# A change to a kernel

A Trainium2 kernel in raw Bass. Each change is traced through the code before it is run; then its result is given, and at the end why.

## The inputs

The reference program's inputs, by name, type and shape:

~~~text
x: float32 [16, 64, 256]
ctx_768: float32 [16, 1024, 192]
L0_xattn_Wq: float32 [256, 256]
L0_xattn_bq: float32 [256]
L0_xattn_Wk: float32 [256, 192]
L0_xattn_bk: float32 [256]
L0_xattn_Wv: float32 [256, 192]
L0_xattn_bv: float32 [256]
L0_attn_w_qkv: float32 [256, 768]
L0_attn_ln_w: float32 [256]
L0_attn_w_proj: float32 [256, 256]
L0_ffn_gate_w: float32 [8, 256]
L0_ffn_w1: float32 [8, 256, 704]
L0_ffn_w2: float32 [8, 704, 256]
L0_ffn_w3: float32 [8, 256, 704]
L0_ffn_sw1: float32 [256, 384]
L0_ffn_sw2: float32 [384, 256]
L0_ffn_sw3: float32 [256, 384]
L1_xattn_Wq: float32 [256, 256]
L1_xattn_bq: float32 [256]
L1_xattn_Wkv: float32 [512, 192]
L1_xattn_bkv: float32 [512]
L1_xattn_Wo: float32 [256, 256]
L1_xattn_bo: float32 [256]
L1_attn_attention_mask: int32 [4, 512]
L1_attn_ln_attn_g: float32 [256]
L1_attn_ln_attn_b: float32 [256]
L1_attn_Wq: float32 [256, 256]
L1_attn_bq: float32 [256]
L1_attn_Wk: float32 [256, 256]
L1_attn_bk: float32 [256]
L1_attn_Wv: float32 [256, 256]
L1_attn_bv: float32 [256]
L1_attn_ln_conv_g: float32 [256]
L1_attn_ln_conv_b: float32 [256]
L1_attn_conv_w: float32 [256, 64, 4]
L1_attn_conv_b: float32 [256]
L1_attn_ln_boom_g: float32 [256]
L1_attn_ln_boom_b: float32 [256]
L1_attn_Wb: float32 [1024, 256]
L1_attn_bb: float32 [1024]
L1_attn_Wu: float32 [256, 1024]
L1_attn_bu: float32 [256]
L1_ffn_router_W: float32 [256, 8]
L1_ffn_router_b: float32 [8]
L1_ffn_W1: float32 [8, 256, 1024]
L1_ffn_b1: float32 [8, 1024]
L1_ffn_W2: float32 [8, 1024, 256]
L1_ffn_b2: float32 [8, 256]
L2_xattn_Wq: float32 [256, 512]
L2_xattn_Wk: float32 [192, 512]
L2_xattn_Wv: float32 [192, 512]
L2_xattn_Wo: float32 [512, 256]
L2_xattn_bo: float32 [256]
L2_attn_theta_log: float32 [128]
L2_attn_nu_log: float32 [128]
L2_attn_gamma_log: float32 [128]
L2_attn_B_re: float32 [128, 256]
L2_attn_B_im: float32 [128, 256]
L2_attn_C_re: float32 [256, 128]
L2_attn_C_im: float32 [256, 128]
L2_attn_D: float32 [256]
L2_ffn_Wg: float32 [256, 8]
L2_ffn_bg: float32 [8]
L2_ffn_W1: float32 [8, 256, 1024]
L2_ffn_W2: float32 [8, 256, 1024]
L2_ffn_W3: float32 [8, 1024, 256]
L3_xattn_Wq: float32 [256, 512]
L3_xattn_Wk: float32 [192, 512]
L3_xattn_Wv: float32 [192, 512]
L3_xattn_Wo: float32 [512, 256]
L3_xattn_bo: float32 [256]
L3_attn_in_proj_w: float32 [256, 1024]
L3_attn_conv_w: float32 [512, 1, 3]
L3_attn_conv_b: float32 [512]
L3_attn_x_proj_w: float32 [512, 544]
L3_attn_dt_proj_w: float32 [512, 512]
L3_attn_dt_proj_b: float32 [512]
L3_attn_out_proj_w: float32 [512, 256]
L3_attn_A_log: float32 [512, 16]
L3_attn_D_param: float32 [512]
L3_ffn_k0: bool [512, 1024]
L3_ffn_k1: bool [1024, 1024]
L3_ffn_k2: bool [1024, 256]
L3_ffn_s0: float32 []
L3_ffn_s1: float32 []
L3_ffn_s2: float32 []
~~~

## The kernel

This version passes the check below. Parts that the changes do not touch are left out, as marked.

~~~python
import concourse.bass as bass
from concourse import mybir
from contextlib import ExitStack
F32 = mybir.dt.float32
F32R = mybir.dt.float32r
U8 = mybir.dt.uint8
I32 = mybir.dt.int32
ALU = mybir.AluOpType
ACT = mybir.ActivationFunctionType
AX = mybir.AxisListType
P = 128
B, S, D = 16, 64, 256
# ... lines 13 to 15 left out
SK, CC = 1024, 192
C1 = CC - P
KT = SK // P
HALF = 512
# ... lines 20 to 23 left out
class Chip:
    SEMS = 36
    def __init__(self, nc):
# ... lines 27 to 43 left out
        self.last_expert = [nc.alloc_semaphore(f"last_expert_{n}") for n in ("rows_out", "rows_spread", "marked", "made", "added")]
# ... lines 45 to 107 left out
    def tile(self, dve, j):
        n = self.n
        if self.ahead and j == NT - 1:
            return
        dve.bn_stats(self.raw[:, j, :], self.src[:, j, :]).then_inc(self.measured, 1)
        dve.wait_ge(self.measured, 2 * j + 1)
        dve.bn_aggr(n.mv[:, j, :], self.raw[:, j, :]).then_inc(self.measured, 1)
# ... lines 115 to 292 left out
class FirstKeys:
    UNITS = 6
    def __init__(self, chip, sb, w):
        self.ct0, self.ct1 = sb(P, SK), sb(P, SK)
        self.Wk0, self.Wv0, self.Wkv1, self.bk = sb(P, D), sb(P, D), sb(P, D), sb(P, DC)
        self.kT, self.v = sb(P, DC, SK), sb(P, KT, D)
        q = "L1_xattn_"
        self.loads = [(self.ct0[:, :], w["ctxT"][0, 0:P])] + [(self.ct1[g * C1:g * C1 + C1, :], w["ctxT"][0, P:CC]) for g in range(2)] + [
            (self.Wk0[:, :], w[q + "Wk"][0:P]), (self.Wkv1[0:C1, :], w[q + "Wk"][P:CC]),
            (self.Wv0[:, :], w[q + "Wv"][0:P]), (self.Wkv1[C1:P, :], w[q + "Wv"][P:CC]), (self.bk[:, :], w[q + "bk"])]
        self.filled, self.ready = chip.first_kv_filled, chip.first_kv_ready
    def products(self, pe, banks, units):
        for n in units:
            j, values, keys = n // 2, banks[n], banks[n + 1]
            pe.matmul(keys, self.Wkv1[0:C1, tile(j // 2)], self.ct1[0:C1, halves(j % 2)], start=True, stop=False)
            for t in range(2):
                pe.matmul(values[:, t * D:(t + 1) * D], self.ct1[C1:P, tile(2 * j + t)], self.Wkv1[C1:P, :],
                          start=(t == 0), stop=False)
            for t in range(2):
                ins = pe.matmul(values[:, t * D:(t + 1) * D], self.ct0[:, tile(2 * j + t)], self.Wv0[:, :],
                                start=False, stop=(t == 1))
            ins.then_inc(self.filled, 1)
            pe.matmul(keys, self.Wk0[:, tile(j // 2)], self.ct0[:, halves(j % 2)], start=False, stop=True
# ... lines 316 to 346 left out
class Features:
    def __init__(self, first, both, dve_copied, act_copied):
        self.first, self.both, self.dve_copied, self.act_copied = first, both, dve_copied, act_copied
    def wait(self, eng, h):
# ... lines 351 to 353 left out
        elif h and self.both:
            eng.wait_ge(self.dve_copied, 1)
            eng.wait_ge(self.act_copied, 1)
        elif h:
            eng.wait_ge(self.act_copied, DC)
def normed_jobs(chip, src, keep, dst, ident, jobs, loads=(), gain=None, twice=False, sets=(), setup=None, early=None,
# ... lines 360 to 368 left out
        by_scalar, by_vector, both, nbanks = LATE_BY_SCALAR, LATE_BY_VECTOR, True, nbanks + DC
    elif first:
        by_scalar, by_vector = (), tuple(range(first, NT))
    with Stage(chip) as st:
# ... lines 373 to 382 left out
        def turn_tiles(pe, tiles):
            for j in tiles:
                if j in by_scalar:
                    pe.wait_ge(act_normed, by_scalar.index(j) + 1)
                elif j in by_vector:
# ... lines 388 to 437 left out
        def _(dve):
# ... lines 439 to 442 left out
            elif first:
# ... lines 444 to 483 left out
        def _(act):
# ... lines 485 to 518 left out
            elif statistics:
# ... lines 520 to 649 left out
def halves(h):
    return slice(h * HALF, (h + 1) * HALF)
# ... lines 652 to 712 left out
def lru(chip, X, xn, xnT, ident, w, front, ahead):
# ... lines 714 to 716 left out
    with ExitStack() as es:
# ... lines 718 to 728 left out
        def recurrence(st, turned, banks, features, act_steps, statistics, next_norm):
            driven, steps, scanned, turned_early, parts_in, read_out, added = st.sems(7)
# ... lines 731 to 736 left out
            def on_pe(pe):
# ... lines 738 to 775 left out
                pe.wait_ge(added, 5)
            def on_dve(dve):
# ... lines 778 to 806 left out
                for j in range(NT):
                    dve.wait_ge(read_out, j + 1)
                    dve.tensor_tensor(X[:, j, :], X[:, j, :], out[j][:, 0:D], ALU.add).then_inc(added, 1)
                    dve.wait_ge(added, j + 1)
# ... lines 811 to 827 left out
def front_views(chip, *shapes):
    views, at = [], 0
    for shape in shapes:
# ... lines 831 to 836 left out
        elif len(shape) == 3:
# ... lines 838 to 846 left out
def tile(j):
    return slice(j * P, (j + 1) * P)
# ... lines 849 to 985 left out
def conv_pool_mlp(chip, X, xn, xnT, ident, w, front, ahead):
# ... lines 987 to 990 left out
    with ExitStack() as es:
# ... lines 992 to 1037 left out
        def pooled(st, turned, banks, features, act_steps, statistics, next_norm):
# ... lines 1039 to 1042 left out
            projected, evicted, queries_pooled, keyed, keys_pooled, valued, added = st.sems(7)
# ... lines 1044 to 1080 left out
            def on_dve(dve):
# ... lines 1082 to 1099 left out
                def by_values(j):
# ... lines 1101 to 1103 left out
                    if j >= 2:
                        dve.wait_ge(added, j - 1)
# ... lines 1106 to 1108 left out
                    dve.tensor_tensor(H[:, j, :], H[:, j, :], t_sb[j % 2][:, :], ALU.add).then_inc(added, 1)
                    dve.wait_ge(added, j + 1)
# ... lines 1111 to 1172 left out
        self.both = self.all_by_expert[:, :, :].rearrange("p e j -> p j e")
# ... lines 1174 to 1241 left out
def routed_experts(chip, X, xn, xnT, ident, logits, K, tables, width, gated, loads_of, ahead, shared=None, step=None, first_kv=None):
# ... lines 1243 to 1248 left out
    RING = 4
    with ExitStack() as es:
# ... lines 1251 to 1283 left out
        with Stage(chip) as st:
# ... lines 1285 to 1303 left out
            steps, ranked, numbered, placed, tabled, shifted, exp_done = st.sems(7)
# ... lines 1305 to 1308 left out
            (padded, turned, taken_ready, up_filled, silu_done, hid_ready, down_filled, given_ready,
             rest_filled, rest_done, first_added, added, earlier_written, all_written) = st.sems(14)
# ... lines 1311 to 1406 left out
            def _(pe):
# ... lines 1408 to 1490 left out
                else:
                    pe.wait_ge(added, 2)
# ... lines 1493 to 1495 left out
            def _(act):
# ... lines 1497 to 1508 left out
                choice.exponent(act).then_inc(exp_done, 1)
# ... lines 1510 to 1554 left out
            def _(dve):
# ... lines 1556 to 1591 left out
                dve.wait_ge(exp_done, 1)
# ... lines 1593 to 1619 left out
                def measure(j):
                    dve.wait_ge(*landed(j))
                    dve.scalar_tensor_tensor(out=X[:, j, :], in0=back[:, j, :], scalar=scale[:, 0, j:j + 1],
                                             in1=X[:, j, :], op0=ALU.mult, op1=ALU.add).then_inc(added, 1)
                    dve.wait_ge(added, j + 1)
# ... lines 1625 to 1683 left out
def capacity_experts(chip, X, xn, xnT, ident, w, front, ahead):
# ... lines 1685 to 1691 left out
    RING = 4
    with ExitStack() as es:
# ... lines 1694 to 1734 left out
        with Stage(chip) as st:
# ... lines 1736 to 1751 left out
            (turned, taken_ready, up_filled, silu_done, hid_ready, down_filled, out_ready, turned_back, given_ready,
             added, steps, ranked, numbered, placed, found, shifted, exp_done) = st.sems(17)
# ... lines 1754 to 1900 left out
            def _(act):
# ... lines 1902 to 1912 left out
                choice.exponent(act).then_inc(exp_done, 1)
# ... lines 1914 to 1931 left out
            def _(dve):
# ... lines 1933 to 1938 left out
                def add_early(j):
                    dve.wait_ge(chip.slots_gathered_early[j // 4], 64)
                    dve.scalar_tensor_tensor(out=X[:, j, :], in0=back_early[:, j, :], scalar=scale[:, 1, j:j + 1],
                                             in1=X[:, j, :], op0=ALU.mult, op1=ALU.add).then_inc(added, 1)
# ... lines 1943 to 1946 left out
                def add_gathered(j):
                    dve.wait_ge(*landed(j))
                    dve.wait_ge(added, j + 1)
                    dve.scalar_tensor_tensor(out=X[:, j, :], in0=back[:, j, :], scalar=kept_scale[:, j:j + 1],
                                             in1=X[:, j, :], op0=ALU.mult, op1=ALU.add).then_inc(added, 1)
                def measure(j):
                    dve.wait_ge(added, NT + j + 1)
# ... lines 1954 to 1981 left out
                dve.wait_ge(exp_done, 1)
# ... lines 1983 to 2008 left out
def one_head_xattn(chip, X, xn, xnT, ident, w, front, ahead):
    nc = chip.nc
    PAIRS, RING = NT, 4
    TURNED, PARTS = 4, 6
    with ExitStack() as es:
        sb = buffers(chip, es)
        ctx = [[sb(P, KT, CC) for _ in range(2)] for _ in range(RING)]
        ct0, ct1 = [[sb(P, SK) for _ in range(2)] for _ in range(RING)], [[sb(P, HALF) for _ in range(2)] for _ in range(RING)]
        q0, q1, of_bias = sb(P, T), sb(P, T), sb(P, PAIRS)
        weights = QueryWeights(chip, sb, front)
        out0, out1 = sb(P, D), sb(C1 + 1, D)
        def load_keys(sync, p):
            for x in range(2):
                b, r = 2 * p + x, p % RING
                sync.dma_start(ct0[r][x][:, :], w["ctxT"][b, 0:P]).then_inc(chip.keys_in[r], 16)
                for h in range(2):
                    sync.dma_start(ct1[r][x][h * C1:h * C1 + C1, :], w["ctxT"][b, P:CC, halves(h)]
# ... lines 2026 to 2029 left out
        def load_first(sync):
            chip.load_far(sync, [(out0[:, :], w["Wv"][0:P]), (out1[0:C1, :], w["Wv"][P:CC]), (out1[C1:C1 + 1, :], w["bv"])])
# ... lines 2032 to 2056 left out
        with Stage(chip) as st:
# ... lines 2058 to 2060 left out
            m0, m1 = st.sbuf(P, P), st.sbuf(C1 + 1, P)
# ... lines 2062 to 2065 left out
            acc_o, acc_m0, acc_m1 = acc_m[:, 0:CC], acc_m[:, D:D + P], acc_m[0:C1, D + P:D + 2 * P]
            acc_y = st.psum(P, HALF)
            (ones_ready, scored, max_ready, shift_ready, exp_done, turned, turned_copied, mixed_filled, inverse_ready,
             mixed_ready, mixed_turned, mixed_copied, y_filled, added, keys_turned, keys_by_act, keys_by_dve, rest_ready) = st.sems(18)
# ... lines 2070 to 2085 left out
            rest = [st.sbuf(P, 4, 2 * C1) for _ in range(2)]
            def keys_part(u):
                r, x, part = TURNED % RING, u // 3, u % 3
                return ct1[r][x][:, :] if part == 2 else ct0[r][x][:, halves(part)]
# ... lines 2090 to 2096 left out
            def _(pe):
# ... lines 2098 to 2114 left out
                def scores(p):
# ... lines 2116 to 2121 left out
                    if p >= 2:
                        pe.wait_ge(exp_done, p - 1)
                    for h in range(2):
                        for x in range(2):
                            b, to = 2 * p + x, slice(x * S, x * S + S)
                            pe.matmul(s[to, halves(h)], q0[:, b * S:b * S + S], ct0[r][x][:, halves(h)],
                                      start=True, stop=False)
                    for h in range(2):
                        for x in range(2):
                            b, to, at = 2 * p + x, slice(x * S, x * S + S), slice(h * C1, h * C1 + C1)
                            ins = pe.matmul(s[to, halves(h)], q1[at, b * S:b * S + S], ct1[r][x][at, :],
# ... lines 2133 to 2138 left out
                def turn(p):
                    pe.wait_ge(exp_done, p + 1)
# ... lines 2141 to 2145 left out
                def output(p):
# ... lines 2147 to 2149 left out
                    if p:
                        pe.wait_ge(added, p)
                    pe.matmul(acc_y[:, 0:D], m0[:, :], out0[:, :], start=True, stop=False)
                    pe.matmul(acc_y[:, 0:D], m1[:, :], out1[:, :], start=False, stop=True).then_inc(y_filled, 1)
                def mix(p):
                    r = p % RING
                    pe.wait_ge(chip.context_in[r], 32 * (p // RING) + 32)
                    pe.wait_ge(turned_copied, p + 1)
                    if p:
                        pe.wait_ge(mixed_copied, p)
                    for k in range(KT):
                        for x in range(2):
                            to = slice(x * S, x * S + S)
                            ins = pe.matmul(acc_o[to, :], probsT[p % 2][:, k, to], ctx[r][x][:, k, :],
                                            start=(k == 0), stop=(k == KT - 1))
                    ins.then_inc(mixed_filled, 1)
                for i in range(PAIRS + 3):
                    if i < PAIRS:
                        scores(i)
                    if i == PAIRS + 2:
                        pe.wait_ge(exp_done, PAIRS - 1)
# ... lines 2171 to 2177 left out
                    if 2 <= i <= PAIRS + 1:
                        mix(i - 2)
# ... lines 2180 to 2190 left out
            def _(act):
                chip.phases.sines(act)
                def exponent(p):
# ... lines 2194 to 2196 left out
                    act.activation(probs[p % 2][:, :], acc_s[p % 2][:, :], ACT.Exp, bias=shift[:, p:p + 1],
                                   accum_out=total[:, p:p + 1]).then_inc(exp_done, 1)
                def keep_mixed(p):
# ... lines 2200 to 2203 left out
                    act.copy(m1[0:C1, :], acc_m1).then_inc(mixed_copied, 1)
# ... lines 2205 to 2215 left out
            def _(dve):
# ... lines 2217 to 2236 left out
                def add(p):
                    dve.wait_ge(y_filled, p + 1)
                    dve.tensor_tensor(X[:, p, :], X[:, p, :], acc_y[:, 0:D], ALU.add).then_inc(added, 1)
                    dve.wait_ge(added, p + 1)
                    statistics.tile(dve, p)
                dve.memset(m1[C1:C1 + 1, :], 1.0).then_inc(ones_ready, 1)
                for i in range(PAIRS + 3):
# ... lines 2244 to 2251 left out
                    if 2 <= i <= PAIRS + 1:
                        dve.wait_ge(exp_done, i - 1)
# ... lines 2254 to 2343 left out
def attend_eight(chip, X, xn, xnT, q0, q1, Wv0, Wv1, Wo, bias, first, first_scores, w, ident, ahead):
# ... lines 2345 to 2349 left out
    with Stage(chip) as st:
        ct0, ct1, ctx = [first[0], st.sbuf(P, SK)], [first[1], st.sbuf(P, HALF)], [first[2], st.sbuf(P, KT, CC)]
# ... lines 2352 to 2364 left out
        (scored, part_most, most_ready, most_turned, top_ready, top_spread, spread_copied, shifted, exp_done, adding,
         partial_ready, summed, inverse_ready, mixed, mixed_copied, values_filled, values_ready, y_filled, added,
# ... lines 2367 to 2374 left out
        def _(sync):
            st.clear_other_set(sync)
            chip.load_far(sync, ahead)
            for b in range(1, B):
# ... lines 2379 to 2381 left out
                sync.dma_start(ct0[x][:, :], w["ctxT"][b, 0:P]).then_inc(keys_in[x], 16)
                for h in range(2):
                    sync.dma_start(ct1[x][h * C1:h * C1 + C1, :], w["ctxT"][b, P:CC, halves(h)]
# ... lines 2385 to 2390 left out
        def _(pool):
# ... lines 2392 to 2394 left out
            for p in range(PAIRS):
                t = probsT[p % 2]
                for n in range(2):
                    pool.wait_ge(exp_done, 2 * p + n + 1)
# ... lines 2399 to 2412 left out
        def _(pe):
            def scores(p):
# ... lines 2415 to 2417 left out
                elif y == 0:
                    pe.wait_ge(keys_in[x], 48 * ((b - 1) // 2) + 48)
                for n in range(2):
                    pe.wait_ge(shifted, 2 * p - 1 + n)
                    for i in range(2):
                        for h in range(2):
                            at, k = slice(h * C1, h * C1 + C1), 2 * n + i
                            pe.matmul(acc_s[:, 4 * n + 2 * h + i, :], ct1[x][at, tile(k)],
# ... lines 2426 to 2428 left out
                for n in range(KT):
                    ins = pe.matmul(acc_s[:, n, :], ct0[x][:, tile(key_tile(n))], q0[:, b, 4 * y:4 * y + 4, :],
# ... lines 2431 to 2445 left out
            def mix_wide(p, following):
# ... lines 2447 to 2449 left out
                elif y == 0:
# ... lines 2451 to 2453 left out
                for n in range(KT):
                    if n % 4 == 0:
                        pe.wait_ge(exp_done, 2 * p + n // 4 + 1)
# ... lines 2457 to 2462 left out
            def mix_rest(p):
                x, y = p // 2 % 2, p % 2
                for n in range(KT):
                    for s in range(2):
                        ins = pe.matmul(acc_m[s * C1:s * C1 + C1, 2 * P:3 * P], ctx[x][:, key_tile(n), P:CC],
# ... lines 2468 to 2482 left out
            def project_values_narrow(g):
                pe.wait_ge(mixed_copied, 4 * g + 4)
                if g:
                    pe.wait_ge(added, g)
                for i in range(HEADS // 2):
                    for s in range(2):
                        pe.matmul(acc_v[s * C1:s * C1 + C1, i, :], Wv0[:, i, s * C1:s * C1 + C1],
# ... lines 2490 to 2495 left out
            def project_out(g):
                pe.wait_ge(values_ready, g + 1)
                for i in range(HEADS // 2):
                    ins = pe.matmul(acc_y, values[:, i, :], Wo[:, i, :], start=(i == 0), stop=(i == HEADS // 2 - 1))
                ins.then_inc(y_filled, 1)
            for p in range(PAIRS + 3):
# ... lines 2502 to 2505 left out
                elif p < PAIRS:
                    scores(p)
                if p >= 6 and p % 4 == 2:
                    project_out((p - 6) // 4)
# ... lines 2510 to 2526 left out
        def _(act):
# ... lines 2528 to 2532 left out
            def exponent(p, n):
                t = probsT[p % 2][:, 4 * n:4 * n + 4, :]
                act.wait_ge(shifted, 2 * p + n + 1)
                act.activation(t, t, ACT.Exp).then_inc(exp_done, 1)
# ... lines 2537 to 2545 left out
            for p in range(PAIRS + 1):
                if p == 0:
                    act.sem_inc(spread_copied, 1)
                elif p < PAIRS:
# ... lines 2550 to 2562 left out
        def _(dve):
# ... lines 2564 to 2589 left out
            def add(g):
# ... lines 2591 to 2593 left out
                dve.tensor_tensor(X[:, g, :], X[:, g, :], acc_y, ALU.add).then_inc(added, 1)
                dve.wait_ge(added, g + 1)
                statistics.tile(dve, g)
            for p in range(PAIRS + 3):
# ... lines 2598 to 2602 left out
                elif p < PAIRS:
# ... lines 2604 to 2614 left out
class FirstScores:
    SCORES_AT, FIND_AT, TURN_AT, TOP_AT, SPREAD_AT, SHIFT_AT, FREE_AT = 14, 15, 16, 17, 18, 19, 22
    def __init__(self, chip, sb, ident, ct0, ct1, q0, q1):
        self.chip, self.ident, self.ct0, self.ct1, self.q0, self.q1 = chip, ident, ct0, ct1, q0, q1
# ... lines 2619 to 2630 left out
        self.before = [None] * 6 + [0, 1, 2, 3, None, None, 4, 5]
# ... lines 2632 to 2643 left out
    def score(self, pe, wait_written):
# ... lines 2645 to 2647 left out
        for n in range(KT):
            pe.matmul(self.acc_s[:, n, :], self.ct0[:, tile(n // 2 % 2 * 4 + n // 4 * 2 + n % 2)], self.q0[:, 0, 0:4, :],
                      start=(n % 2 == 0), stop=False)
        for n in range(2):
            for i in range(2):
                for h in range(2):
                    at = slice(h * C1, h * C1 + C1)
                    ins = pe.matmul(self.acc_s[:, 4 * n + 2 * h + i, :], self.ct1[at, tile(2 * n + i)], self.q1[at, 0, 0:4, :],
# ... lines 2656 to 2691 left out
def eight_head_xattn(chip, X, xn, xnT, ident, w, Wq, ahead):
# ... lines 2693 to 2695 left out
    with ExitStack() as es:
# ... lines 2697 to 2699 left out
        ct0, ct1, ctx = sb(P, SK), sb(P, HALF), sb(P, KT, CC)
        first_scores = FirstScores(chip, sb, ident, ct0, ct1, q0, q1)
        def first_batch(sync):
            sync.dma_start(ct0[:, :], w["ctxT"][0, 0:P]).then_inc(chip.first_keys_in, 16)
            for h in range(2):
                sync.dma_start(ct1[h * C1:h * C1 + C1, :], w["ctxT"][0, P:CC, halves(h)]).then_inc(chip.first_keys_in, 16)
# ... lines 2706 to 2745 left out
        attend_eight(chip, X, xn, xnT, q0, q1, Wv0, Wv1, Wo, bias, (ct0, ct1, ctx), first_scores, w, ident, ahead)
# ... lines 2747 to 2749 left out
def sixteen_head_xattn(chip, X, xn, xnT, ident, w, front, ahead):
    nc = chip.nc
    HEADS, DH = 16, 16
    QUADS, STEPS = B * 2, B * 4
    PER_BATCH = 4
    MORE = STEPS - FirstKeys.UNITS // 2
    UNITS = 4
    HT = KT // 2
    with ExitStack() as es:
# ... lines 2759 to 2761 left out
        kv = chip.first_kv
        Wk0, Wv0, Wkv1, bk = kv.Wk0, kv.Wv0, kv.Wkv1, kv.bk
# ... lines 2764 to 2766 left out
        def second_batch(sync):
            sync.dma_start(second_ct0[:, :], w["ctxT"][1, 0:P]).then_inc(chip.first_keys_in, 16)
            for g in range(2):
                sync.dma_start(second_ct1[g * C1:g * C1 + C1, :], w["ctxT"][1, P:CC]).then_inc(chip.first_keys_in, 16)
            chip.first_keys += 3
        def shifts(dve, chain):
            for m in range(DC):
                chain.link(dve.tensor_scalar(shift[:, m, :], side[:, :], bq[:, m:m + 1], None, ALU.mult))
        jobs = []
        for h in range(2):
            for m in range(DC):
                def write(eng, acc, m=m, h=h):
                    src = acc.rearrange("p (b s) -> p b s", s=S)
                    for t in range(2):
                        dst = a[:, 8 * h:8 * h + 8, m, t, :]
                        if is_scalar_engine(eng):
                            ins = eng.activation(dst, src, ACT.Identity, bias=shift[:, m, t:t + 1], scale=side[:, t:t + 1])
                        else:
                            ins = eng.tensor_scalar(dst, src, bq[:, m:m + 1], side[:, t:t + 1], ALU.add, ALU.mult)
                    return ins
                jobs.append((h, [(Wq[:, k, tile(m)], xnT[:, k, halves(h)]) for k in range(DC)], (P, HALF),
                             ("dve", "act")[m], write))
        normed_jobs(chip, X, xn, xnT, ident, jobs,
                    loads=[(Wo[:, :, :], w["Wo"]), (bias[:, :], w["bo"].partition_broadcast(P)),
                           (own[:, :], w["own_channels"]), (bv[:, :], w["bv"])], setup=shifts, also=second_batch,
                    then={"dve": lambda dve, done: chip.wait_far(dve)})
        with Stage(chip) as st:
            ct0, ct1 = [kv.ct0, second_ct0], [kv.ct1, second_ct1]
            kT = [kv.kT, st.sbuf(P, DC, SK)]
            v = [kv.v] + [st.sbuf(P, KT, D) for _ in range(2)]
            probs = [st.sbuf(P, UNITS, HALF) for _ in range(2)]
            probsT = st.sbuf(P, 2, UNITS, HT, P)
            negmax, total = st.sbuf(P, 2, 2, UNITS), st.sbuf(P, 2, 2, UNITS)
            low, gap, factor, part = st.sbuf(P, UNITS), st.sbuf(P, 2, UNITS), st.sbuf(P, 2, UNITS), st.sbuf(P, 2, UNITS)
            whole, inverse, weight = st.sbuf(P, UNITS), st.sbuf(P, UNITS), st.sbuf(P, 2, UNITS)
            spread, scale, scaled, both = st.sbuf(P, 2, P), st.sbuf(P, 2 * P), st.sbuf(P, 2 * P), st.sbuf(P, P)
            mT = [st.sbuf(P, DC, P) for _ in range(2)]
            acc_s = [st.psum(P, HALF) for _ in range(UNITS)]
            acc_t = [st.psum(P, HT, P) for _ in range(2)]
            acc_k = st.psum(P, HALF)
            acc_oy = st.psum(P, HALF)
            acc_o, acc_scale, acc_y = acc_oy[:, 0:2 * P], acc_oy[:, 2 * P:4 * P], acc_oy[:, 2 * P:4 * P]
            ctx_in = st.sems(2)
            (scored, max_ready, exp_done, turned, copied_by_dve, copied_by_act, mixed, low_ready, gap_ready, factor_ready,
             part_ready, whole_ready, inverse_ready, weight_ready, spread_ready, spread_turned, scale_ready, scaled_ready,
             both_ready, mixed_ready, y_filled, added, kv_filled, kv_ready, biased) = st.sems(25)
            statistics = Statistics(chip, st, X, twice=True)
            block = st.block()
            def bank(n):
                return acc_k[:, :] if n % 2 else acc_s[0][:, :]
            def after_first(n):
                return n - kv.UNITS
            @block.sync
            def _(sync):
                st.clear_other_set(sync)
                chip.load_far(sync, ahead)
                for b in range(2, B):
                    x = b % 2
                    sync.wait_ge(kv_filled, after_first(2 * PER_BATCH * (b - 1)))
                    sync.dma_start(ct0[x][:, :], w["ctxT"][b, 0:P]).then_inc(ctx_in[x], 16)
                    for g in range(2):
                        sync.dma_start(ct1[x][g * C1:g * C1 + C1, :], w["ctxT"][b, P:CC]).then_inc(ctx_in[x], 16)
                chip.wait_far(sync)
            @block.gpsimd
            def _(pool):
                pool.tensor_tensor(X[:, :, :], X[:, :, :], bias[:, :].unsqueeze(1).broadcast_to([P, NT, D]), ALU.add
                                   ).then_inc(biased, 1)
                def per_half(t):
                    return t[:, :].unsqueeze(1).broadcast_to([P, 2, UNITS])
                for q in range(QUADS):
                    x = q % 2
                    pool.wait_ge(low_ready, q + 1)
                    pool.tensor_tensor(gap[:, :, :], per_half(low), negmax[:, x, :, :], ALU.subtract).then_inc(gap_ready, 1)
                    pool.wait_ge(factor_ready, q + 1)
                    pool.tensor_tensor(part[:, :, :], factor[:, :, :], total[:, x, :, :], ALU.mult).then_inc(part_ready, 1)
                    pool.wait_ge(part_ready, q + 1)
                    pool.tensor_tensor(whole[:, :], part[:, 0, :], part[:, 1, :], ALU.add).then_inc(whole_ready, 1)
                    pool.wait_ge(inverse_ready, q + 1)
                    pool.tensor_tensor(weight[:, :, :], factor[:, :, :], per_half(inverse), ALU.mult).then_inc(weight_ready, 1)
                    pool.wait_ge(weight_ready, q + 1)
                    if q:
                        pool.wait_ge(spread_turned, q)
                    pool.tensor_tensor(spread[:, :, :].rearrange("p h (i d) -> p (h i) d", i=UNITS),
                                       weight[:, :, :].rearrange("p h i -> p (h i)").unsqueeze(2)
                                       .broadcast_to([P, 2 * UNITS, 2 * DH]),
                                       own[:, :].unsqueeze(1).broadcast_to([P, 2 * UNITS, 2 * DH]), ALU.mult
# ... lines 2853 to 2863 stand in the diff
                    if n == 2 * PER_BATCH:
# ... lines 2865 to 2873 stand in the diff
                    for t in range(2):
# ... lines 2875 to 2888 stand in the diff
                    for i in range(UNITS):
                        at = slice(32 * i, 32 * i + 32)
                        pe.matmul(acc_s[i][:, :], a[at, b, c, :, :], kT[b % 2][at, c, halves(h)], start=True, stop=True
                                  ).then_inc(scored, 1)
                def turn(s, i):
                    pe.wait_ge(exp_done, UNITS * s + i + 1)
                    if i >= 2:
                        pe.wait_ge(copied_by_dve, 3 * s + i - 1)
                    elif s and i == 1:
                        pe.wait_ge(copied_by_act, s)
                    elif s:
                        pe.wait_ge(copied_by_dve, 3 * s)
                    for k in range(HT):
                        ins = pe.transpose(acc_t[i % 2][:, k, :], probs[s % 2][:, i, tile(k)], ident[:, :])
# ... lines 2903 to 2916 stand in the diff
                            c0 = c * P + 32 * i
                            ins = pe.matmul(acc_o[at, h * P:h * P + P], v[b % 3][:, h * HT + k, c0:c0 + 32],
                                            probsT[:, s % 2, i, k, :], start=(k == 0), stop=(k == HT - 1))
                    ins.then_inc(mixed, 1)
                def turn_spread(q):
# ... lines 2922 to 2927 stand in the diff
                def output(g):
                    pe.wait_ge(mixed_ready, 4 * g + 4)
                    for c in range(DC):
                        ins = pe.matmul(acc_y, mT[g % 2][:, c, :], Wo[:, c, :], start=(c == 0), stop=(c == DC - 1))
                    ins.then_inc(y_filled, 1)
# ... lines 2933 to 2943 stand in the diff
                        project(kv.UNITS + 2 * s)
                    if s >= 10 and s % 8 == 2:
                        output((s - 10) // 8)
                    if 1 <= s <= STEPS:
                        turn(s - 1, 2)
                        turn(s - 1, 3)
                idle_products(chip, pe, acc_s[0], 6)
            @block.scalar
# ... lines 2952 to 2958 stand in the diff
                        act.activation(kT[b % 2][:, j // 2, halves(j % 2)], bank(n), ACT.Identity,
                                       bias=bk[:, j // 2:j // 2 + 1]).then_inc(kv_ready, 1)
                    else:
                        if j == 0 and b >= 3:
                            act.wait_ge(mixed, PER_BATCH * (b - 2))
                        act.copy(v[b % 3][:, 2 * j:2 * j + 2, :], bank(n).rearrange("p (k d) -> p k d", k=2)
                                 ).then_inc(kv_ready, 1)
                def exponent(s, i):
                    x, h = s // 2 % 2, s % 2
                    act.wait_ge(max_ready, UNITS * s + i + 1)
                    if s >= 2:
                        act.wait_ge(turned, UNITS * (s - 2) + i + 1)
                    act.activation(probs[s % 2][:, i, :], acc_s[i][:, :], ACT.Exp, bias=negmax[:, x, h, i:i + 1],
                                   accum_out=total[:, x, h, i:i + 1]).then_inc(exp_done, 1)
                def factors(q):
                    act.wait_ge(gap_ready, q + 1)
                    if q:
                        act.wait_ge(weight_ready, q)
                    act.activation(factor[:, :, :], gap[:, :, :], ACT.Exp).then_inc(factor_ready, 1)
                def keep_last(s):
                    act.wait_ge(turned, UNITS * s + 4)
                    if s >= 2:
                        act.wait_ge(mixed, s - 1)
                    act.copy(probsT[:, s % 2, 3, :, :], acc_t[1][:, :, :]).then_inc(copied_by_act, 1)
                for s in range(STEPS + 1):
                    if s < STEPS:
                        for i in range(UNITS):
                            exponent(s, i)
# ... lines 2987 to 2994 stand in the diff
            @block.vector
            def _(dve):
                def largest(s, i):
                    dve.wait_ge(scored, UNITS * s + i + 1)
                    dve.tensor_reduce(negmax[:, s // 2 % 2, s % 2, i:i + 1], acc_s[i][:, :], AX.X, ALU.max, negate=True
                                      ).then_inc(max_ready, 1)
                def lowest(q):
                    x = q % 2
                    dve.wait_ge(max_ready, 2 * UNITS * (q + 1))
                    if q:
                        dve.wait_ge(gap_ready, q)
                    dve.tensor_tensor(low[:, :], negmax[:, x, 0, :], negmax[:, x, 1, :], ALU.min).then_inc(low_ready, 1)
                def keep(s, i):
                    dve.wait_ge(turned, UNITS * s + i + 1)
                    if s >= 2:
                        dve.wait_ge(mixed, s - 1)
                    dve.tensor_copy(probsT[:, s % 2, i, :, :], acc_t[i % 2][:, :, :]).then_inc(copied_by_dve, 1)
                def invert(q):
                    dve.wait_ge(whole_ready, q + 1)
                    dve.reciprocal(inverse[:, :], whole[:, :]).then_inc(inverse_ready, 1)
                def finish(q):
                    b, c = q // 2, q % 2
                    g, at = b // 2, b % 2 * S
                    dve.wait_ge(spread_turned, q + 1)
                    dve.tensor_copy(scale[:, :], acc_scale).then_inc(scale_ready, 1)
                    dve.wait_ge(scale_ready, q + 1)
                    dve.tensor_tensor(scaled[:, :], acc_o, scale[:, :], ALU.mult).then_inc(scaled_ready, 1)
                    dve.wait_ge(scaled_ready, q + 1)
                    dve.tensor_tensor(both[:, :], scaled[:, 0:P], scaled[:, P:2 * P], ALU.add).then_inc(both_ready, 1)
                    dve.wait_ge(both_ready, q + 1)
                    if g >= 2 and q % 4 == 0:
                        dve.wait_ge(y_filled, g - 1)
                    dve.scalar_tensor_tensor(out=mT[g % 2][:, c, at:at + S], in0=both[:, 0:S], scalar=bv[:, c:c + 1],
                                             in1=both[:, S:2 * S], op0=ALU.add, op1=ALU.add).then_inc(mixed_ready, 1)
                def add(g):
                    if g == 0:
                        dve.wait_ge(biased, 1)
                    dve.wait_ge(y_filled, g + 1)
                    dve.tensor_tensor(X[:, g, :], X[:, g, :], acc_y, ALU.add).then_inc(added, 1)
                    dve.wait_ge(added, g + 1)
                    statistics.tile(dve, g)
                for s in range(STEPS + 3):
                    if s < STEPS:
                        for i in range(UNITS):
                            largest(s, i)
                        if s % 2:
                            lowest(s // 2)
                    if 1 <= s <= STEPS:
                        keep(s - 1, 0)
                        keep(s - 1, 1)
                    if s >= 3 and s % 2 == 1:
                        finish((s - 3) // 2)
                    if s >= 2 and s % 2 == 0 and s // 2 <= QUADS:
                        invert(s // 2 - 1)
                    if s >= 10 and s % 8 == 2:
                        add((s - 10) // 8)
                    if 1 <= s <= STEPS:
                        keep(s - 1, 2)
                statistics.close(dve)
def selective_scan_front(chip, w):
    Win, cw, cb = front_views(chip, (DC, 4 * D), (4, 3), (4,))
    return (Win, cw, cb), [(Win[:, :, :], w["in_proj_w"]), (cw[:, :, :], w["conv_w"]), (cb, w["conv_b"])]
def selective_scan(chip, X, xn, xnT, ident, w, front, ahead):
    nc = chip.nc
    CH, NS = 512, 16
    C = CH // P
    with ExitStack() as es:
        sb = buffers(chip, es)
        u, gate, delta = (sb(P, C, T) for _ in range(3))
        brows = sb(P, NT, NS)
        Win, cw, cb = front
        A, Dp, dtb = sb(P, NS, C), sb(P, C), sb(P, C)
        Wo = sb(P, C, D)
        diag = [sb(P, NT, P) for _ in range(2)]
        decay = [sb(P, B, S) for _ in range(2)]
        odd = sb(P, DC, T)
        early = es.enter_context(ExitStack())
        Wx, Wdt = (buffers(chip, early)(P, C, n) for n in (2 * NS, CH))
        rows_dram = nc.dram_tensor("state_rows", [NS, T], F32, kind="Internal").ap()
        with ExitStack() as inner:
# ... lines 3075 to 3080 left out
            def prepared_by_halves(st, turned, banks, features, act_steps, statistics, next_norm):
                (filled, u_kept, act_kept, convolved, activated, links, projected, rows_kept, rows_turned, rows_ready, rates_ready,
                 magnitude, exp_done, raised, log_done, du_ready, turned_back, copied, last_copied, kept) = st.sems(20)
                RING, EARLY_GATES = 4, 2
# ... lines 3085 to 3105 left out
                def on_pe(pe):
                    def wait_bank(n):
# ... lines 3108 to 3112 left out
                        elif before < first_step:
                            pe.wait_ge(act_kept, before - C + 1)
                        elif before < late_gate:
# ... lines 3116 to 3181 left out
                def on_act(act, done):
# ... lines 3183 to 3195 left out
                    def exponents(h, m):
# ... lines 3197 to 3204 left out
                        act.activation(em, em, ACT.Exp, scale=-1.0).then_inc(exp_done, 1)
# ... lines 3206 to 3258 left out
                def on_dve(dve):
# ... lines 3260 to 3274 left out
                    def raise_by_one(q):
                        em, pm, z, _, _ = part(q)
                        dve.wait_ge(exp_done, q // 2 * C + q % 2 * 2 + 2)
# ... lines 3278 to 3319 left out
        ROUNDS, UNITS = C // 2 * NS, C * NS
        with Stage(chip) as st:
            crow = [st.sbuf(P, T) for _ in range(2)]
            QUADS, STATES = UNITS // 4, 8
# ... lines 3324 to 3326 left out
            (diag_ready, exp_done, driven, scanned, read_by_pool, read_by_dve, paired, summed, kept, gated, last_gated, projected,
             added) = st.sems(13)
# ... lines 3329 to 3336 left out
            def _(sync):
                st.clear_other_set(sync)
                for m in range(ROUNDS):
                    if m >= 2 and m % 2 == 0:
                        sync.wait_ge(read_by_pool, m)
                    elif m >= 2:
# ... lines 3343 to 3349 left out
            def _(pe):
# ... lines 3351 to 3382 left out
                def project_out(j, c):
                    return pe.matmul(out(j), u[:, c, tile(j)], Wo[:, c, :], start=(c == 0), stop=(c == C - 1))
                for j in range(EARLY):
                    if j % 2 == 0:
                        pe.wait_ge(scanned, UNITS - 1 + j // 2)
                    for c in range(2):
                        if j == 0:
                            pe.wait_ge(gated, c + 1)
                        project_out(j, c)
                pe.wait_ge(gated, C - 1)
                pe.wait_ge(last_gated, 1)
                for j in range(NT):
                    for c in range(2 if j < EARLY else 0, C):
                        ins = project_out(j, c)
                    ins.then_inc(projected, 1)
                pe.wait_ge(added, 1)
                idle_products(chip, pe, out(0), 4)
            @block.scalar
            def _(act):
# ... lines 3402 to 3407 left out
                def decays(n):
# ... lines 3409 to 3411 left out
                    act.activation(decay[n % 2][:, :, 1:S], delta[:, c, :].rearrange("p (b s) -> p b s", s=S)[:, :, 1:S],
                                   ACT.Exp, scale=A[:, s, c:c + 1]).then_inc(exp_done, 1)
# ... lines 3414 to 3421 left out
            def _(dve):
                def scan(n):
                    if n >= 2:
                        dve.wait_ge(exp_done, n - 1)
# ... lines 3426 to 3429 left out
                    elif p >= 0:
# ... lines 3431 to 3443 left out
                for n in range(UNITS):
# ... lines 3445 to 3447 left out
                    elif n % 4 == 3:
# ... lines 3449 to 3459 left out
                for j in range(NT):
                    dve.wait_ge(projected, j + 1)
                    dve.tensor_tensor(X[:, j, :], X[:, j, :], out(j), ALU.add).then_inc(added, 1)
                    dve.wait_ge(added, j + 1)
# ... lines 3464 to 3491 left out
def local_attention(chip, X, xn, xnT, ident, w, W, ahead):
# ... lines 3493 to 3495 left out
    with ExitStack() as es:
# ... lines 3497 to 3602 left out
        with Stage(chip) as st:
# ... lines 3604 to 3612 left out
            (scored, max_ready, shifted, exp_done, summed, inverted, normed, turned, turned_copied, mixed, mixed_copied,
             y_filled, added, late_kept) = st.sems(14)
# ... lines 3615 to 3635 left out
            def _(pe):
# ... lines 3637 to 3664 left out
                def mix(g):
                    pe.wait_ge(turned_copied, 2 * g + 2)
                    if g:
                        pe.wait_ge(mixed_copied, g)
                    else:
                        pe.wait_ge(late_kept, 4 * DC)
                    for c in range(DC):
                        for x in range(2):
                            for y in range(2):
                                for k in range(2):
                                    for n in range(2):
                                        t = 2 * y + k
                                        at = slice(n * S, n * S + S)
                                        ins = pe.matmul(acc_m[n][t * 32:t * 32 + 32, (2 * c + x) * S:(2 * c + x + 1) * S],
                                                        v[at, 2 * g + x, 4 * c + t, :],
                                                        probsT[g % 2][at, x, 2 * y + c, k * S:k * S + S],
                                                        start=True, stop=True)
                    ins.then_inc(mixed, 1)
                def output(g):
                    pe.wait_ge(mixed_copied, g + 1)
                    if g:
                        pe.wait_ge(added, g)
# ... lines 3687 to 3689 left out
                for i in range(GROUPS + 4):
# ... lines 3691 to 3694 left out
                    if 0 <= i - 3 < GROUPS:
                        mix(i - 3)
# ... lines 3697 to 3702 left out
            def _(act):
                def exponent(g):
                    act.wait_ge(shifted, g + 1)
                    act.activation(blocks(probs[g % 3]), blocks(probs[g % 3]), ACT.Exp).then_inc(exp_done, 1)
# ... lines 3707 to 3736 left out
            def _(dve):
# ... lines 3738 to 3747 left out
                def normalise(g):
                    t, n = blocks(probs[g % 3]), total[g % 2]
                    dve.wait_ge(exp_done, g + 1)
# ... lines 3751 to 3755 left out
                def add(g):
                    dve.wait_ge(y_filled, g + 1)
                    dve.tensor_tensor(X[:, g, :], X[:, g, :], acc_y[:, 0:D], ALU.add).then_inc(added, 1)
                    dve.wait_ge(added, g + 1)
# ... lines 3760 to 3823 left out
def layouts(inputs):
# ... lines 3825 to 3869 left out
    for p in ("L2_xattn_", "L3_xattn_"):
# ... lines 3871 to 3876 left out
        rest = np.zeros((2, C1, 4, 2, 64), np.float32)
# ... lines 3878 to 3885 left out
    for n, x in enumerate("kv"):
# ... lines 3887 to 3961 left out
~~~

## The check

Each version is built for the chip and then run in the instruction-level simulator with its race detector on. The run must end, and the outputs must be finite and agree with the reference within bounds. A version can fail by a data race, a semaphore race, a deadlock, NaN or inf, wrong values, a read of memory that it has not written, or a refusal by the build. The simulator fills memory that was never written with NaN and refuses most reads of bytes that still belong to an earlier tile.

## Change 1, to the kernel above

~~~diff
--- before.py
+++ after.py
@@ -2853,11 +2853,6 @@
                                        ).then_inc(spread_ready, 1)
             @block.tensor
             def _(pe):
-                def bank_free(n):
-                    if n % 2 == 0:
-                        pe.wait_ge(exp_done, UNITS * (after_first(n) // 2) + 1)
-                    elif after_first(n - 1) > 0:
-                        pe.wait_ge(kv_ready, after_first(n - 1))
                 def project(n):
                     j, x = n // 2 % PER_BATCH, n // 2 // PER_BATCH % 2
                     values, keys = bank(n), bank(n + 1)
@@ -2865,9 +2860,12 @@
                         pe.wait_ge(chip.first_keys_in, 16 * chip.first_keys)
                     elif j == 0:
                         pe.wait_ge(ctx_in[x], 48 * (n // 2 // PER_BATCH // 2))
-                    bank_free(n)
-                    bank_free(n + 1)
-                    pe.matmul(keys, Wkv1[0:C1, tile(j // 2)], ct1[x][0:C1, halves(j % 2)], start=True, stop=False)
+                    if after_first(n) > 0:
+                        pe.wait_ge(kv_ready, after_first(n) - 1)
+                    pe.matmul(keys, Wk0[:, tile(j // 2)], ct0[x][:, halves(j % 2)], start=True, stop=False)
+                    pe.wait_ge(exp_done, UNITS * (after_first(n) // 2) + 1)
+                    pe.matmul(keys, Wkv1[0:C1, tile(j // 2)], ct1[x][0:C1, halves(j % 2)], start=False, stop=True
+                              ).then_inc(kv_filled, 1)
                     for t in range(2):
                         pe.matmul(values[:, t * D:(t + 1) * D], ct1[x][C1:P, tile(2 * j + t)], Wkv1[C1:P, :],
                                   start=(t == 0), stop=False)
@@ -2875,14 +2873,12 @@
                         ins = pe.matmul(values[:, t * D:(t + 1) * D], ct0[x][:, tile(2 * j + t)], Wv0[:, :],
                                         start=False, stop=(t == 1))
                     ins.then_inc(kv_filled, 1)
-                    pe.matmul(keys, Wk0[:, tile(j // 2)], ct0[x][:, halves(j % 2)], start=False, stop=True
-                              ).then_inc(kv_filled, 1)
                 def scores(s):
                     b, c, h = s // 4, s % 4 // 2, s % 2
-                    if after_first(2 * s + 2) > 0:
-                        pe.wait_ge(kv_ready, after_first(2 * s + 2))
+                    if after_first(2 * s + 1) > 0:
+                        pe.wait_ge(kv_ready, after_first(2 * s + 1))
                     if 1 <= s <= MORE:
-                        pe.wait_ge(kv_ready, 2 * (s - 1) + 1)
+                        pe.wait_ge(kv_ready, 2 * s)
                     for i in range(UNITS):
                         if s:
                             pe.wait_ge(exp_done, UNITS * (s - 1) + i + 1)
@@ -2903,14 +2899,12 @@
                     ins.then_inc(turned, 1)
                 def mix(s):
                     b, c, h = s // 4, s % 4 // 2, s % 2
-                    if after_first(2 * PER_BATCH * b + 4 * h + 3) > 0:
-                        pe.wait_ge(kv_ready, after_first(2 * PER_BATCH * b + 4 * h + 3))
+                    if after_first(2 * PER_BATCH * b + 4 * h + 4) > 0:
+                        pe.wait_ge(kv_ready, after_first(2 * PER_BATCH * b + 4 * h + 4))
                     pe.wait_ge(copied_by_dve, 3 * s + 3)
                     pe.wait_ge(copied_by_act, s + 1)
-                    if s >= 2:
+                    if s >= 2 and h == 0:
                         pe.wait_ge(scaled_ready, s // 2)
-                    if s >= 9 and s % 8 == 1:
-                        pe.wait_ge(added, s // 8)
                     for k in range(HT):
                         for i in range(UNITS):
                             at = slice(32 * i, 32 * i + 32)
@@ -2922,6 +2916,8 @@
                     pe.wait_ge(spread_ready, q + 1)
                     if q:
                         pe.wait_ge(scale_ready, q)
+                    if q >= 4 and q % 4 == 0:
+                        pe.wait_ge(added, q // 4)
                     for h in range(2):
                         ins = pe.transpose(acc_scale[:, h * P:h * P + P], spread[:, h, :], ident[:, :])
                     ins.then_inc(spread_turned, 1)
@@ -2933,11 +2929,12 @@
                 for s in range(STEPS + 3):
                     if s < STEPS:
                         scores(s)
+                    if s >= 3 and s % 2 == 1:
+                        mix(s - 3)
+                        mix(s - 2)
                     if 1 <= s <= STEPS:
                         turn(s - 1, 0)
                         turn(s - 1, 1)
-                    if 2 <= s < STEPS + 2:
-                        mix(s - 2)
                     if s >= 3 and s % 2 == 1:
                         turn_spread((s - 3) // 2)
                     if s < MORE:
@@ -2952,7 +2949,7 @@
             def _(act):
                 def project_out(n):
                     b, j = n // 2 // PER_BATCH, n // 2 % PER_BATCH
-                    act.wait_ge(kv_filled, after_first(n + 1))
+                    act.wait_ge(kv_filled, after_first(n + 2) if n % 2 == 0 else after_first(n))
                     if n % 2:
                         if j == 0 and b >= 2:
                             act.wait_ge(scored, UNITS * PER_BATCH * (b - 1))
@@ -2987,8 +2984,8 @@
                         if s % 2:
                             factors(s // 2)
                     if s < MORE:
+                        project_out(kv.UNITS + 2 * s + 1)
                         project_out(kv.UNITS + 2 * s)
-                        project_out(kv.UNITS + 2 * s + 1)
                     if s:
                         keep_last(s - 1)
                 statistics.root(act)
~~~

### Trace

**Step 1. The hunks in order.**
- `bank_free` is removed; it held waits on `exp_done` and `kv_ready`.
- `project(n)`: keys (`acc_k`) are finished first and values (`acc_s[0]`) second, so the two `kv_filled` increments swap. The `kv_ready` and `exp_done` waits are now inline.
- `scores(s)`: both `kv_ready` counts are renumbered.
- `mix(s)`: the `kv_ready` count is renumbered, `scaled_ready` is awaited only for `h == 0`, and the `added` wait is removed. It writes `acc_o`, columns 0-255 of `acc_oy`.
- `turn_spread(q)`: gains `pe.wait_ge(added, q // 4)` for q = 4, 8, ... It writes columns 256-511 of `acc_oy`.
- PE loop: `mix(s - 3)` and `mix(s - 2)` now run together on odd s, before `turn(s - 1, 0)`.
- ACT: `project_out` waits are renumbered, and the odd unit is evicted before the even one.

Constants: UNITS = 4, `kv.UNITS` = 6, STEPS = 64, MORE = 61, QUADS = 32, `after_first(n)` = n - 6.

**Step 2. `kv_filled` numbering.** `project(6 + 2s)` raises `kv_filled` to 2s + 1 after keys and 2s + 2 after values. ACT on odd n = 7 + 2s waits `after_first(n)` = 2s + 1; on even n = 6 + 2s it waits `after_first(n + 2)` = 2s + 2. Both agree. At s = 60 the last values are count 122. The sync queue waits `after_first(2 * PER_BATCH * (b - 1))`, which for b = 2 is 2: the pair n = 6, 7 is complete, values included. The matmuls complete in program order by the Trainium skill's TensorE page, so `ct0` and `ct1` are free then.

**Step 3. Is `acc_k` free when keys restart?** The wait is `kv_ready` ≥ `after_first(n) - 1` = 2s - 1. ACT now evicts keys first, so pair s - 1's keys are count 2s - 1. For s = 0 there is no wait, and no earlier project in this stage used the bank. Closed by the inline `kv_ready` wait.

**Step 4. Is `acc_s[0]` free for values?** `exp_done` ≥ 4s + 1 stands before the second keys matmul, hence before the values. Exponent (s, 0) itself waits for `max_ready`, so both readers are past. The next `scores(s)` needs the values evicted: pair s - 1's values are count 2s, and the wait is `2 * s`. At s = 61 it asks 122, exactly the total.

**Step 5. New operands.** `Wk0` with `ct0[x]` and `Wkv1[0:C1]` with `ct1[x][0:C1]` are the same operand pairs as before; start and stop merely exchange ends, with the first 128-row matmul covering all of the keys output. The `ctx_in` or `first_keys_in` wait still stands ahead of both.

**Step 6. Reads of `kT` and `v`.** `scores(s)` needs keys pair s, whose count is 2s - 5, equal to `after_first(2 * s + 1)`. `mix(s)` with half h needs values through n = 8b + 4h + 2, whose count is 8b + 4h - 2, equal to `after_first(8b + 4h + 4)`. Both match.

**Step 7. Can the paired mixes deadlock?** `mix(i)` now runs at iteration i + 3 for even i and i + 2 for odd i.
- First trip, s = 3: `mix(0)` and `mix(1)` need copies 3 and 6 from DVE, made by `keep(0, 2)` in DVE iteration 1 and `keep(1, 2)` in iteration 2.
- Middle, s = 11: DVE `keep(10, 0)` needs `mixed` ≥ 9, so `mix(8)`, which PE issues in iteration 11 ahead of `turn(10, 0)`. `mix(9)` needs `keep(9, 2)` from DVE iteration 10.
- Last, s = 65: `mix(62)` and `mix(63)`.
- ACT's wait for `mixed` ≥ 4(b - 2) needs mix 4b - 9, while iteration 4b - 3 has already issued mix 4b - 5.

No cycle appears.

**Step 8. Does `acc_o` survive until `finish` reads it?** `mix(2q)` waits `scaled_ready` ≥ q, so `finish(q - 1)` has read `acc_o`. `mix(2q + 1)` follows directly on the PE queue, and no DVE read of this bank by `finish(q)` starts until `spread_turned` reaches q + 1, after both mixes. Dropping that wait for h = 1 costs nothing.

**Step 9. What did the removed `added` wait protect?** `acc_oy = st.psum(P, HALF)` is 512 fp32, one 2 KiB bank. `acc_y` and `acc_scale` are columns 256-511, `acc_o` columns 0-255. `output(g)` fills `acc_y` at PE iteration 10 + 8g, and DVE reads it in `add(g)`: `dve.tensor_tensor(X[:, g, :], X[:, g, :], acc_y, ALU.add)`.

Before the change, `mix(8)` was issued in iteration 10 ahead of `output(0)`, and `mix(9)` in iteration 11 waited `added` ≥ 1. Now `output(0)` is followed by `turn(9, 2)`, `turn(9, 3)`, `scores(11)`, then `mix(8)`. The relocated `added` wait sits in `turn_spread(4)`, after both mixes. The bytes of `acc_spread` and `acc_y` are protected by it; the bank is not.

**Step 10. A correction of a name in step 9.** The columns protected are `acc_scale`, there miswritten as `acc_spread`; the conclusion stands.

**Step 11. Does some other wait place `mix(8)` after `add(0)`?** DVE iteration 10 runs `largest(10, *)`, `keep(9, 0)`, `keep(9, 1)`, `invert(4)`, `add(0)`, `keep(9, 2)`. PE's waits between `output(0)` and `mix(8)`:
- `turn(9, 2)`: `copied_by_dve` ≥ 28, from `keep(9, 0)`, before `add(0)`.
- `turn(9, 3)`: `copied_by_dve` ≥ 29, from `keep(9, 1)`, before it.
- `scores(11)`: `exp_done` up to 44, from exponent (10, 3), which needs `largest(10, 3)`, before it; and `kv_ready` ≥ 22, from ACT's iteration 10 evictions, fed by PE.
- `mix(8)`: `copied_by_dve` ≥ 27 (`keep(8, 2)`, DVE iteration 9), `copied_by_act` ≥ 9, `scaled_ready` ≥ 4 (`finish(3)`, iteration 9). All precede it.

`mix(9)` is the first to ask for copy 30, from `keep(9, 2)`, which follows `dve.wait_ge(added, g + 1)`. So `mix(9)` is ordered and `mix(8)` is not.

**Step 12. Does disjoint placement in the bank excuse it?** `mix(8)` writes all four 32-partition quadrants (`slice(32 * i, 32 * i + 32)`), and `add(0)` reads all 128 partitions. The Trainium skill's PSUM page says a TensorE write with a VectorE access in one bank and quadrant collides even at disjoint columns, and that the guard goes by bank × quadrant, not by address. The same gap repeats for g = 0 to 6, with `mix(8 + 8g)`; g = 7 has no later mix.

**Step 13. Forecast.** The renumbered semaphores and reordered projections hold, and no deadlock or stale read was found. The one fault is the unordered pair `mix(8 + 8g)` on PE and `add(g)` on DVE in the bank of `acc_oy`, first met at g = 0. The bytes differ, so values would likely stay right; a detector counting bank conflicts should report a data race.

Verdict before the run: it fails with a data race (chance of passing: 12 in 100).

### Result

The version failed with a data race.

~~~text
PsumBankConflict: PSUM bank conflict (core 0): PE WRITE(acc257) and the earlier DVE READ(acc257) both use PSUM bank 7, partitions 0-31, and nothing orders them: the earlier instruction is DVE instruction #581 and engine PE is only synchronized with DVE instructions through #579.
Prior Instruction I-9936 : DVE TensorTensor wait:S[stage_1_13]>=1 out=[dt.float32@x_tokens_set:[[2048, 128], [1, 256]]] in=[dt.float32@x_tokens_set:[[2048, 128], [1, 256]], dt.float32@acc257_set+256:[[512, 128], [1, 256]]] op=AluOpType.add  update:S[stage_1_12]++1
Current Instruction I-4925 :  PE Matmult wait:S[stage_1_16]>=4 out=[dt.float32@acc257_set:[[512, 32], [1, 128]]] in=[dt.float32@buf234_set:[[4096, 128], [1, 128]], dt.float32@buf231_set:[[2048, 128], [1, 32]]] start_tensor_calc=True stop_tensor_calc=False tile_size=(128, 32) tile_position=(0, 0) 
~~~

## Trying a fix

Steps 9 and 11 found this: the message's DVE read at `acc257_set+256` is `add`'s `acc_y`, the PE write `mix(8 + 8g)` into `acc_o`, both in bank 7. A repair must await `added` before that mix; moving the misplaced wait from `turn_spread` covers both.

~~~diff
--- before.py
+++ after.py
@@ -2906,4 +2906,6 @@
                     if s >= 2 and h == 0:
                         pe.wait_ge(scaled_ready, s // 2)
+                    if s >= 8 and s % 8 == 0:
+                        pe.wait_ge(added, s // 8)
                     for k in range(HT):
                         for i in range(UNITS):
@@ -2917,6 +2919,4 @@
                     if q:
                         pe.wait_ge(scale_ready, q)
-                    if q >= 4 and q % 4 == 0:
-                        pe.wait_ge(added, q // 4)
                     for h in range(2):
                         ins = pe.transpose(acc_scale[:, h * P:h * P + P], spread[:, h, :], ident[:, :])
~~~

`mix(8 + 8g)` now waits for `added` ≥ g + 1, and `turn_spread(4 + 4g)` follows it on the PE queue. The deadlock risk is small: PE meets the wait in iteration 11 + 8g, while `add(g)` in DVE iteration 10 + 8g needs only work that PE issued by then. The last such mix, `mix(56)`, asks for 7 of 8 counts. A hidden second fault in the renumbered projections remains possible, but their counts agree. Chance of passing: 90 in 100.

The patched version passed the check.

The patched version passed, so the check finds `mix(8 + 8g)` ordered after `add(g)`; it was not run on a chip. The patch cures the fault and keeps the paired mixes. It gives up the overlap of that mix with `add(g)`, which the shared bank forbids. The wait taken out of `turn_spread` is not missed, as the mix precedes it on PE. The try's "must await `added`" is too strict: a wait in `mix(8 + 8g)` for `copied_by_dve` ≥ 30 + 24g would order it too, since `keep(9 + 8g, 2)` follows `add(g)` on DVE.

## Why change 1 failed

The deciding rule, in the Trainium skill's PSUM page and in the message, is that ordering goes by bank and quadrant, not by bytes. In the kernel before the change `mix(8)` was issued in iteration 10, ahead of `output(0)`, and `mix(9)` waited for `added`.

On a chip, an overlap raises `PSUM_COLLISION`, and colliding reads mostly return wrong data (not run).

The trace in hindsight. The forecast of a data race was right, and step 11 decided it.

Step 9's "`acc_spread`" should be `acc_scale`, as step 10 corrected. Step 13 is false for a chip where it says that "values would likely stay right": by the PSUM page, colliding readers mostly get wrong data, even at disjoint columns.

The patched version keeps the renumbered `kv_filled` and `kv_ready` counts, the paired mixes and the dropped `scaled_ready` wait, so its pass settles those doubts in the simulator.

To carry over. When a matmul moves in a shared PSUM bank, list every read and write of that bank by another engine, other columns included, and check that waits, direct or through other engines, order each one against the matmul where the two share a 32-partition quadrant.
